# A change to a kernel

A Trainium2 kernel in raw Bass. Each change is traced through the code before it is run; then its result is given, and at the end why.

## The inputs

The reference program's inputs, by name, type and shape:

~~~text
x: float32 [4, 1024, 256]
ctx_768: float32 [4, 64, 192]
L0_xattn_Wq: float32 [256, 256]
L0_xattn_bq: float32 [256]
L0_xattn_Wk: float32 [192, 256]
L0_xattn_bk: float32 [256]
L0_xattn_Wv: float32 [192, 256]
L0_xattn_bv: float32 [256]
L0_ffn_Wg: float32 [8, 256]
L0_ffn_W1: float32 [8, 256, 1024]
L0_ffn_b1: float32 [8, 1024]
L0_ffn_W2: float32 [8, 1024, 256]
L0_ffn_b2: float32 [8, 256]
~~~

## The kernel

This version passes the check below. Parts that the changes do not touch are left out, as marked.

~~~python
from contextlib import ExitStack
import concourse.bass as bass
from concourse import mybir
P = 128
F32 = mybir.dt.float32
F32R = mybir.dt.float32r
BF16 = mybir.dt.bfloat16
F16 = mybir.dt.float16
I32 = mybir.dt.int32
ALU = mybir.AluOpType
ACT = mybir.ActivationFunctionType
AX = mybir.AxisListType
EPS = 1e-5
ROUNDER = 12582912.0
TOP_K = 2
CAP_RATIO = 1.05
def upto(value):
    return max(value, 0) if isinstance(value, int) else value
def xattn_moe(nc, x, ctx, Wq, bq, Wk, bk, Wv, bv, Wg, W1, b1, W2, b2, out):
    B, S, D = x.shape
    T = B * S
    KEYS, CD = ctx.shape[1:]
    E, _, H = W1.shape
    C = int(round(TOP_K * T * CAP_RATIO / E))
    TILES = T // P
    PAIRS = TILES // 2
    PB = PAIRS // B
    KD = D // P
    HC = H // P
    CR = CD - P
    ST = -(-C // P)
    UT = 3
    UE = ST // UT
    LAST = (C - (ST - 1) * P + 1) // 2 * 2
    SLOTS = ST * P
    MOST = SLOTS + C - 1 - ((ST - 1) * P + LAST)
    UNITS = E * UE
    BODY = 2 * UE
    ROW = D + E
    NT = E * ST
    KG = KEYS + E + 1
    XW = ROW + 1
    EW = E + 1
    RW = ROW + 8
    XR = 8
    STEPS = PAIRS + 4
    X1 = 8
    CH = 8
    EARLY = TILES - CH
    assert TILES == 4 * CH
    CHOICES = TOP_K * E
    CHUNKS = TILES // CH
    HALF_ROW = (P - 1) / (2.0 * P)
    assert (ST - 1) * P + LAST <= MOST < SLOTS and CHOICES * TILES == 512 and CHOICES * CH == P and CH * P == 1024 and CHUNKS == 4
    assert KD == 2 and PB == 4 and ST % UT == 0 and UE == 3 and KEYS == 64 and P < CD <= 2 * P and TILES % 2 == 0
    with ExitStack() as stack:
        def sb(name, shape, dt=F32):
            return stack.enter_context(nc.sbuf_tensor(name, shape, dt))
        def sem(name):
            return stack.enter_context(nc.semaphore(name))
        rows_dram = nc.dram_tensor("rows_scratch", (T + P, RW), F32).ap()
        bank = [stack.enter_context(nc.psum_tensor(f"bank{i}", [P, 512], F32)) for i in range(8)]
        ps_xT, ps_score, ps_att, ps_place, ps_table = bank[0], (bank[1], bank[6]), bank[3:5], bank[5], bank[7]
        ps_pT, ps_count, ps_zeros = bank[2][:, 0:P], bank[2][:, P:2 * P], bank[2][:, 2 * P:4 * P]
        ps_up, ps_turn, ps_y = bank[0:3], bank[3:5], bank[5:8]
        ps_back = (ps_y[2], ps_turn[1], ps_turn[0])
        ident = sb("ident", [P, P])
        zeros = sb("zeros", [P, RW])
        b1_sb = sb("b1_sb", [E * HC, P])
        b1T = sb("b1T", [P, E * HC])
        slot_token = sb("slot_token", [P, NT], I32)
        unit_token = sb("unit_token", [P, BODY, UT], I32)
        w1_raw = sb("w1_raw", [P, KD, H])
        w2_raw = sb("w2_raw", [P, HC, D])
        w1_hi, w1_lo = [sb("w1_hi0", [P, KD, H], F32R)], [sb("w1_lo0", [P, KD, H], F32R)]
        w2_hi, w2_lo = [sb("w2_hi0", [P, HC, D], F32R)], [sb("w2_lo0", [P, HC, D], F32R)]
        b2_wide = sb("b2_wide", [P, 2, D])
        trash_gelu = sb("trash_gelu", [P, 1])
        gathered = sb("gathered", [P, 3, UT, RW])
        early = ExitStack()
        def tmp(name, shape, dt=F32):
            return early.enter_context(nc.sbuf_tensor(name, shape, dt))
        iota_odd = tmp("iota_odd", [P, P, CH], F16)
        iota_slot = tmp("iota_slot", [P, TOP_K, P, CH], F16)
        iota_tile = tmp("iota_tile", [P, TOP_K, NT, CH], F16)
        token_in = tmp("token_in", [P, CH])
        token_no = tmp("token_no", [P, TOP_K, TILES], F16)
        expert_no = tmp("expert_no", [P, TOP_K, TILES, E])
        first_slot = tmp("first_slot", [P, TOP_K, TILES, E])
        trash = tmp("trash", [P, 1])
        before = tmp("before", [P, P], BF16)
# ... lines 92 to 152 left out
        slot = tmp("slot", [P, CHUNKS, TOP_K, CH])
        slot_lo = tmp("slot_lo", [P, CHUNKS, TOP_K, CH], F16)
        tile_of = tmp("tile_of", [P, CHUNKS, TOP_K, CH], F16)
        slot_hot = tmp("slot_hot", [P, 2, TOP_K, P, CH], F16)
        tile_hot = tmp("tile_hot", [P, 2, TOP_K, NT, CH], F16)
        tokens_hot = tmp("tokens_hot", [P, 2, TOP_K, NT, CH], F16)
        table = tmp("table", [P, NT])
        table0 = tmp("table0", [P, NT])
        early.close()
        gate_of = sb("gate_of", [P, 3, UT])
        w1_hi.append(sb("w1_hi1", [P, KD, H], F32R))
        w1_lo.append(sb("w1_lo1", [P, KD, H], F32R))
        w2_hi.append(sb("w2_hi1", [P, HC, D], F32R))
        w2_lo.append(sb("w2_lo1", [P, HC, D], F32R))
        in_hi = [sb(f"in_hi{i}", [P, KD, UT * P], F32R) for i in range(2)]
        in_lo = [sb(f"in_lo{i}", [P, KD, UT * P], F32R) for i in range(2)]
        h_f32 = sb("h_f32", [P, 3, UT * P])
        h_hi = [sb(f"h_hi{i}", [P, HC, UT * P], F32R) for i in range(2)]
        h_lo = [sb(f"h_lo{i}", [P, HC, UT * P], F32R) for i in range(2)]
        yT = sb("yT", [P, KD, UT * P])
        y_sum = sb("y_sum", [P, UT, D])
        y_out = sb("y_out", [P, 2, UT, D])
        ctx_in, wk_in, wq_in, wv_in = sem("ctx_in"), sem("wk_in"), sem("wq_in"), sem("wv_in")
        bk_in, bq_in, bv_in, b1_in, wg_in = sem("bk_in"), sem("bq_in"), sem("bv_in"), sem("b1_in"), sem("wg_in")
        consts, routing_consts = sem("consts"), sem("routing_consts")
        zeroed, padded = sem("zeroed"), sem("padded")
        filled = sem("filled")
        prep_pe = sem("prep_pe")
        ctxT_copied, wq_centred, wqT_copied, key_made = sem("ctxT_copied"), sem("wq_centred"), sem("wqT_copied"), sem("key_made")
        wg_centred, small_copied, bq_wide_made, bv_wide_made = sem("wg_centred"), sem("small_copied"), sem("bq_wide_made"), sem("bv_wide_made")
        a_copied, c_copied = sem("a_copied"), sem("c_copied")
        wvT_copied, vg_copied, values_zeroed, values_made = sem("wvT_copied"), sem("vg_copied"), sem("values_zeroed"), sem("values_made")
        pool_waits, act_waits, dve_waits, pe_waits = sem("pool_waits"), sem("act_waits"), sem("dve_waits"), sem("pe_waits")
        x_in = [sem(f"x_in{i}") for i in range(XR)]
# ... lines 187 to 203 left out
        same_choice_made = sem("same_choice_made")
        counts_made, counts_copied, place_made = sem("counts_made"), sem("counts_copied"), sem("place_made")
        iota_scaled = sem("iota_scaled")
        token_no_made = sem("token_no_made")
        tile_hot_made, hot_made, hot_free = sem("tile_hot_made"), sem("hot_made"), sem("hot_free")
        slots_ready = sem("slots_ready")
        w1_in, w2_in = sem("w1_in"), sem("w2_in")
        b2_in = [sem("b2_in0"), sem("b2_in1")]
        w1_hi_made, w1_lo_made, w2_hi_made, w2_lo_made = sem("w1_hi_made"), sem("w1_lo_made"), sem("w2_hi_made"), sem("w2_lo_made")
        rows_in = [sem(f"rows_in{i}") for i in range(3)]
        first_in = [sem(f"first_in{i}") for i in range(UT)]
        gelu_loaded = sem("gelu_loaded")
        unit_token_made, gate_copied = sem("unit_token_made"), sem("gate_copied")
        rows_normed = sem("rows_normed")
        turned, in_hi_made, in_lo_made = sem("turned"), sem("in_hi_made"), sem("in_lo_made")
        up_made, gelu_made, h_hi_made, h_lo_made = sem("up_made"), sem("gelu_made"), sem("h_hi_made"), sem("h_lo_made")
        yT_made, yT_copied = sem("yT_made"), sem("yT_copied")
        down_made, y_summed, y_ready, y_added = sem("down_made"), sem("y_summed"), sem("y_ready"), sem("y_added")
        x_pairs = x.rearrange("b s d -> (b s) d").rearrange("(n t p) d -> n p t d", t=2, p=P)
        out_pairs = out[0:T, :].rearrange("(n t p) d -> n p t d", t=2, p=P)
        rows_pairs = rows_dram[0:T, :].rearrange("(n t p) d -> n p t d", t=2, p=P)
        rows_batches = rows_dram[0:T, :].rearrange("(n t p) d -> n p t d", t=4, p=P)
        w1_view = W1.rearrange("e (k p) h -> e p k h", p=P)
        w2_view = W2.rearrange("e (c p) d -> e p c d", p=P)
        def one(view, i):
            if isinstance(i, int):
                return view[i]
            names = "abc"[:len(view.shape) - 1]
            return view[bass.ds(i, 1)].rearrange(f"o {' '.join(names)} -> (o {names[0]}) {' '.join(names[1:])}")
        def cols(ap, start, size):
            return ap[:, start:start + size] if isinstance(start, int) else ap[:, bass.ds(start, size)]
        def due(s, lag):
            return 0 <= s - lag < PAIRS
        def batch_due(s, lag):
            batch, rest = divmod(s - lag - 4, 2)
            return batch if rest == 0 and 1 <= batch <= TILES // 4 else None
        def routing_due(s, lag):
            chunk, rest = divmod(s - 8 - lag, CH // 2)
            return chunk if rest == 0 and 0 <= chunk < CHUNKS - 1 else None
        def steps_of_part3(eng, step):
            for it in range(UNITS // BODY):
                for u in range(BODY):
                    step(it, u, it == UNITS // BODY - 1)
        def tile_rows(u, j):
            return LAST if u % UE == UE - 1 and j == UT - 1 else P
        def token_rows(u, j):
            return C - (ST - 1) * P if u % UE == UE - 1 and j == UT - 1 else P
        def unit_cols(u):
            return (UT - 1) * P + tile_rows(u, UT - 1)
        def behind_across(it, u):
            return u % UE == 0 and not (it == UNITS // BODY - 1 and u >= UE)
        def is_across(u, last):
            return u % UE == UE - 1 and not last
        assert B == 4
        routed = []
        block = stack.enter_context(nc.Block())
        @block.sync
        def _(sp):
            def load_x(pair, ring):
                sp.dma_start(x_sb[:, ring, :, 0:D], x_pairs[pair]).then_inc(x_in[ring], 16)
            sp.dma_start(ctx_sb[:, :, 0:CD], ctx.rearrange("b k c -> (b k) c").rearrange("(n p) c -> p n c", p=P)).then_inc(ctx_in, 16)
            sp.dma_start(wk_sb[:, 0, 0:D], Wk[0:P, :]).then_inc(wk_in, 16)
            sp.dma_start(wk_sb[0:CR, 1, 0:D], Wk[P:CD, :]).then_inc(wk_in, 16)
            sp.dma_start(wg_sb[:], Wg).then_inc(wg_in, 16)
# ... lines 268 to 275 left out
            def load_w1(e):
                sp.dma_start(w1_raw[:], one(w1_view, e)).then_inc(w1_in, 16)
            def load_w2(e):
                sp.dma_start(w2_raw[:], one(w2_view, e)).then_inc(w2_in, 16)
            def load_b2(e, ring):
                sp.dma_start(b2_wide[:, ring], (b2[e:e + 1] if isinstance(e, int) else b2[bass.ds(e, 1)]).to_broadcast([P, D])).then_inc(b2_in[ring], 16)
            def store_rows(batch):
                sp.wait_ge(rows_gated, batch)
                sp.wait_ge(shift2_made, 2 * batch)
                first = 2 * (batch - 1) % X1
                sp.dma_start(rows_batches[batch - 1][:, :, D:RW], x1[:, first:first + 2, :, D:RW].rearrange("p n t d -> p (n t) d")).then_inc(rows_stored[first // 2], 16)
# ... lines 287 to 301 left out
            def step3(it, u, last):
# ... lines 303 to 305 left out
                if u % UE == 0:
                    sp.wait_ge(w1_hi_made, 4 * e + 4)
                    sp.wait_ge(w1_lo_made, 4 * e + 4)
                    load_w1(e + 1)
                    sp.wait_ge(w2_hi_made, 4 * e + 4)
                    sp.wait_ge(w2_lo_made, 4 * e + 4)
                    load_w2(e + 1)
                    sp.wait_ge(y_summed, UT * UE * e + UT)
                    load_b2(e + 1, (u // UE + 1) % 2)
            sp.wait_ge(rows_in[1], 16 * UT)
            steps_of_part3(sp, step3)
            sp.wait_ge(y_added, 16 * (UT * UNITS + 2 * UT))
        @block.gpsimd
        def _(pool):
            n = 0
            def const(ins):
                nonlocal n
                n += 1
                ins.then_inc(consts, 1)
# ... lines 325 to 333 left out
            def routing_constants(part):
# ... lines 335 to 338 left out
                if part == 1:
                    pool.wait_ge(filled, 2)
                    pool.tensor_scalar(first_slot[:, 0], expert_no[:, 0], 1.0, -HALF_ROW, ALU.mult, ALU.add).then_inc(routing_consts, 1)
                    pool.tensor_scalar(first_slot[:, 1], expert_no[:, 1], 1.0, HALF_ROW - (C - 1.0) / P, ALU.mult, ALU.add).then_inc(routing_consts, 1)
                if part == 2:
                    pool.iota(iota_odd[:], [[2, P], [0, CH]], base=1 - P, channel_multiplier=0, **small).then_inc(routing_consts, 1)
# ... lines 345 to 348 left out
                if part == 4:
                    pool.wait_ge(routing_consts, 3)
                    for k in range(TOP_K):
                        for c in range(CHUNKS):
                            pool.tensor_scalar(token_no[:, k, CH * c:CH * (c + 1)], token_in[:], 2.0 ** (c - 1 - 8 * k), 0.0, ALU.mult, ALU.add).then_inc(token_no_made, 1)
                    pool.tensor_scalar(trash[:], trash[:], 2.0 ** -13, 0.0, ALU.mult, ALU.add).then_inc(routing_consts, 1)
                    pool.memset(ones_bf[:], 1.0).then_inc(routing_consts, 1)
                    pool.memset(before[:], 1.0 / P).then_inc(filled, 1)
# ... lines 357 to 368 left out
            def step1(s):
                if due(s, 1):
# ... lines 371 to 373 left out
                    if p > 1:
                        pool.wait_ge(scores_read, p - 1)
                    pool.tensor_scalar(var1[:, r], ssq[:, r], 1.0, EPS, ALU.mult, ALU.add).then_inc(var1_made, 1)
                    pool.wait_ge(var1_made, p + 1)
                    pool.tensor_tensor(rstd1[:, r], var1[:, r], minus_half[:], ALU.pow).then_inc(rstd1_made, 1)
                if due(s, 4):
# ... lines 380 to 382 left out
                    pool.tensor_scalar(var2[:, r], ssq2[:, r], 1.0, EPS, ALU.mult, ALU.add)
                    pool.tensor_scalar(nmean2[:, r], x1[:, p % X1, :, ROW], float(D) ** 0.5, 0.0, ALU.mult, ALU.add).then_inc(var2_made, 1)
                    pool.wait_ge(var2_made, p + 1)
                    pool.tensor_tensor(x1[:, p % X1, :, XW], var2[:, r], minus_half[:], ALU.pow).then_inc(rstd2_made, 1)
# ... lines 387 to 390 left out
            def scale_logits(batch):
                first, cut = 2 * (batch - 1) % X1, slice(4 * (batch - 1), 4 * batch)
                pool.wait_ge(gsub_made, batch)
                pool.wait_ge(rstd2_made, 2 * batch)
                pool.tensor_tensor(glog[:, cut].rearrange("p (n t) e -> p n t e", t=2), gsub[:, cut].rearrange("p (n t) e -> p n t e", t=2),
                                   x1[:, first:first + 2, :, XW:XW + 1].to_broadcast([P, 2, 2, E]), ALU.mult).then_inc(glog_made, 1)
# ... lines 397 to 401 left out
            def unit_tokens(it, u):
                unit, index = BODY * it + u, u % BODY
                pool.tensor_copy(unit_token[:, index], cols(slot_token, UT * unit, UT)).then_inc(unit_token_made, 1)
            def gather(it, u, j):
                ring, index, n_rows = u % 3, u % BODY, tile_rows(u, j)
                if j == 0:
                    pool.wait_ge(unit_token_made, BODY * it + u + 1)
                    pool.sem_inc(pool_waits, 1)
                pool.indirect_dma_start(
                    gathered[0:n_rows, ring, j, :], None, rows_dram[:, :],
                    bass.IndirectOffsetOnAxis(ap=unit_token[0:n_rows, index, j:j + 1], axis=0),
                ).then_inc(rows_in[ring], 16)
# ... lines 414 to 419 left out
            for u in range(3):
                for j in range(UT):
                    n_rows = tile_rows(u, j)
                    pool.indirect_dma_start(
                        gathered[0:n_rows, u, j, :], None, rows_dram[:, :],
                        bass.IndirectOffsetOnAxis(ap=slot_token[0:n_rows, UT * u + j:UT * u + j + 1], axis=0),
                    ).then_inc(rows_in[u] if u else first_in[j], 16)
            for u in range(3):
                unit_tokens(0, u)
            def tokens_of(it, u):
                unit = BODY * it + u
                pool.wait_ge(turned, unit - 2)
                pool.wait_ge(gate_copied, unit - 2)
                unit_tokens(it, u)
# ... lines 434 to 436 left out
            def step3(it, u, last):
# ... lines 438 to 441 left out
                for j in range(UT):
                    if more:
                        gather(it, u + 4, j)
                    n_rows, tile = token_rows(u, j), UT * unit + j
                    pool.wait_ge(y_ready, tile + UT + 1)
                    pool.wait_ge(y_added, 16 * (tile + 2 * UT))
                    pool.sem_inc(pool_waits, 1)
                    pool.indirect_dma_start(
# ... lines 450 to 454 left out
        def _(act):
# ... lines 456 to 463 left out
            for k in range(KD):
                act.activation(bq_wide[:, k], ones[:], ACT.Copy, scale=bq_sb[:, k:k + 1]).then_inc(bq_wide_made, 1)
            act.wait_ge(bv_in, 16)
            for k in range(KD):
                act.activation(bv_wide[:, k], ones[:], ACT.Copy, scale=bv_col[:, k:k + 1]).then_inc(bv_wide_made, 1)
            act.wait_ge(routing_consts, 1)
            for k in range(TOP_K):
                act.activation(iota_slot[:, k], iota_odd[:], ACT.Copy, scale=(0.5 / P, -0.5 / P)[k]).then_inc(iota_scaled, 1)
            def w1_high(e, par, b):
                w1h, raw = (a[:].rearrange("p k (b h) -> p (k b) h", b=2) for a in (w1_hi[par], w1_raw))
                act.copy(w1h[:, b], raw[:, b]).then_inc(w1_hi_made, 1)
            def w2_high(e, par, b):
                w2h, raw = (a[:].rearrange("p (b c) d -> p b (c d)", b=4) for a in (w2_hi[par], w2_raw))
                act.copy(w2h[:, b], raw[:, b]).then_inc(w2_hi_made, 1)
            def copy_counts(chunk):
                act.wait_ge(counts_made, chunk + 1)
                act.copy(tile_counts[:, P * chunk:P * (chunk + 1)], ps_count).then_inc(counts_copied, 1)
            def gate_exp(batch):
                act.wait_ge(glog_made, batch)
                cut = slice(4 * (batch - 1), 4 * batch)
                act.activation(gexp[:, cut], glog[:, cut], ACT.Exp).then_inc(gexp_made, 1)
            def step1(s):
                if due(s, 3):
                    p = s - 3
                    act.wait_ge(pT_made, p + 1)
                    if p > 1:
                        act.wait_ge(att_made, p - 1)
                    act.copy(pT[:, p % 2], ps_pT).then_inc(pT_copied, 1)
                if due(s, 1):
                    p = s - 1
                    act.wait_ge(scores_made, p + 1)
                    act.copy(x_sb[:, p % XR, :, D:XW], ps_score[p % 2][:, 0:2 * KG].rearrange("p (t c) -> p t c", t=2)[:, :, KEYS:KG]).then_inc(xg_copied, 1)
                if due(s, 0):
                    act.wait_ge(xT_made, s + 1)
                    if s > 1:
                        act.wait_ge(scores_made, s - 1)
                    act.copy(xT[:, s % 2], ps_xT[:].rearrange("p (k t) -> p k t", k=KD)).then_inc(xT_copied, 1)
                if due(s, 1):
                    p = s - 1
# ... lines 503 to 543 left out
            def normalise(it, u, j):
                ring, m = u % 3, tile_rows(u, j)
                act.wait_ge(rows_in[ring], 16 * UT * (2 * it + u // 3 + (ring > 0)))
                act.sem_inc(act_waits, 1)
                act.activation(gathered[0:m, ring, j, 0:D], gathered[0:m, ring, j, 0:D], ACT.Identity, scale=gathered[0:m, ring, j, XW:XW + 1], bias=gathered[0:m, ring, j, ROW:XW]).then_inc(rows_normed, 1)
            def input_high(it, u):
                unit, N = BODY * it + u, unit_cols(u)
                for k in range(KD):
                    act.wait_ge(turned, unit + 1)
                    act.wait_ge(up_made, upto(HC * (unit - 1) + 1))
                    act.copy(in_hi[u % 2][:, k, 0:N], ps_turn[k][:, 0:N]).then_inc(in_hi_made, 1)
            def gelu(it, u, c):
                unit, N = BODY * it + u, unit_cols(u)
                e, chunk = 2 * it + u // UE, HC * u + c
                n = HC * unit + c
                act.wait_ge(up_made, n + 2)
                act.wait_ge(h_lo_made, upto(n - 2))
                act.sem_inc(act_waits, 1)
                act.activation(h_f32[:, chunk % 3, 0:N], ps_up[chunk % 3][:, 0:N], ACT.Gelu, bias=cols(b1T, HC * e + c, 1)).then_inc(gelu_made, 1)
# ... lines 563 to 572 left out
            def copy_across(it, u, half):
                e, N = 2 * it + u // UE, unit_cols(u)
                act.wait_ge(yT_made, KD * e + half + 1)
                act.copy(yT[:, half, 0:N], ps_y[half][:, 0:N]).then_inc(yT_copied, 1)
            def scale(it, u, j):
                unit, m = BODY * it + u, tile_rows(u, j)
                act.wait_ge(y_added, 16 * (UT * unit + j + 1))
                act.wait_ge(y_summed, UT * (unit + 1) + j + 1)
                act.sem_inc(act_waits, 1)
                act.activation(y_out[0:m, u % 2, j], y_sum[0:m, j], ACT.Copy, scale=gate_of[0:m, u % 3, j:j + 1]).then_inc(y_ready, 1)
            def step3(it, u, last):
                unit = BODY * it + u
# ... lines 585 to 632 left out
        def _(dve):
# ... lines 634 to 646 left out
            dve.wait_ge(wg_in, 16)
            dve.tensor_reduce(wg_mean[:, 0:1], wg_sb[:], AX.X, ALU.add).then_inc(wg_centred, 1)
            dve.wait_ge(wg_centred, 1)
            dve.tensor_scalar(wg_mean[:, 1:2], wg_mean[:, 0:1], 1.0 / D, None, ALU.mult).then_inc(wg_centred, 1)
            dve.wait_ge(wg_centred, 2)
            dve.tensor_scalar(wg_mid[:], wg_sb[:], wg_mean[:, 1:2], None, ALU.subtract).then_inc(wg_centred, 1)
            dve.wait_ge(prep_pe, 2)
            dve.tensor_reduce(wq_mean[:, 0], bank[1][:].rearrange("p (k i) -> p k i", k=KD), AX.X, ALU.add).then_inc(wq_centred, 1)
            dve.wait_ge(wq_centred, 1)
            dve.tensor_scalar(wq_mean[:, 1], wq_mean[:, 0], 1.0 / D, None, ALU.mult).then_inc(wq_centred, 1)
            dve.wait_ge(wq_centred, 2)
            for k in range(KD):
                dve.tensor_scalar(wqT[:, k], bank[1][:, k * D:(k + 1) * D], wq_mean[:, 1, k:k + 1], None, ALU.subtract).then_inc(wqT_copied, 1)
            dve.wait_ge(bk_in, 16)
            for k in range(KD):
                dve.wait_ge(prep_pe, 3 + k)
                dve.tensor_scalar(keyT[:, k], bank[2 + k][:, 0:B * KEYS], bk_sb[:, k:k + 1], float(D) ** -0.5, ALU.add, ALU.mult).then_inc(key_made, 1)
            dve.wait_ge(prep_pe, 5)
            g_ps = bank[0][:, E * HC:E * HC + KD * E]
# ... lines 666 to 668 left out
            dve.wait_ge(consts, 1)
            dve.tensor_reduce(same_choice[:], ident[:].rearrange("p (k t e) -> p k e t", k=TOP_K, t=CH), AX.X, ALU.add).then_inc(same_choice_made, 1)
            for k in range(KD):
                dve.wait_ge(prep_pe, 6 + k)
                dve.tensor_copy(a_sb[:, k, :, 0:KEYS], bank[5 + k][:, 0:B * KEYS].rearrange("p (b i) -> p b i", b=B)).then_inc(a_copied, 1)
            def key_biases():
                dve.wait_ge(prep_pe, 8)
                dve.tensor_copy(c_sb[:], bank[7][:, 0:B * KEYS]).then_inc(c_copied, 1)
            def value_weights():
                dve.wait_ge(prep_pe, 9)
                dve.tensor_copy(wvT[:], bank[3][:].rearrange("p (k i) -> p k i", k=KD)).then_inc(wvT_copied, 1)
            def value_gates():
                dve.wait_ge(prep_pe, 10)
                dve.wait_ge(wv_in, 48)
                dve.tensor_copy(wv_sb[:, :, D:XW], bank[4][:, 0:2 * EW].rearrange("p (n e) -> p n e", n=2)).then_inc(vg_copied, 1)
                dve.tensor_copy(bv_sb[:, D:XW], bank[4][:, 2 * EW:3 * EW]).then_inc(vg_copied, 1)
            def values(two):
                dve.wait_ge(prep_pe, 11 + two)
                dve.wait_ge(vg_copied, 2)
                dve.wait_ge(values_zeroed, 1)
                for b in (2 * two, 2 * two + 1):
                    made = slice(b % 2 * KEYS, (b % 2 + 1) * KEYS)
                    for t in range(2):
                        dve.tensor_tensor(v_sb[t * KEYS:(t + 1) * KEYS, b, t], bank[5 + 2 * two][made, 0:XW], bv_sb[made], ALU.add).then_inc(values_made, 1)
            n = 0
            def then(ins, meanwhile=lambda: None):
                nonlocal n
                n += 1
                ins.then_inc(route, 1)
                meanwhile()
                dve.wait_ge(route, n)
            def by_chunk(ap, c0, c1):
                return ap[:, CH * c0:CH * c1].rearrange("p (c t) e -> p c t e", t=CH)
            def by_row(ap, c0, c1):
                return ap[:, CH * c0:CH * c1].rearrange("p (c t) e -> p c (t e)", t=CH)
            def wide(ap):
                return ap.rearrange("p c (t o) -> p c t o", o=1).to_broadcast([*ap.shape, E])
            def choose_first(c0, c1, meanwhile=lambda: None):
                first, starts = choice[:, c0:c1, 0], by_chunk(first_slot[:, 0], c0, c1)
                then(dve.scalar_tensor_tensor(out=by_row(same, c0, c1), in0=by_row(gsub, c0, c1), scalar=0.0, in1=by_row(first_slot[:, 0], c0, c1), op0=ALU.is_equal, op1=ALU.mult))
                then(dve.tensor_reduce(first, by_chunk(same, c0, c1), AX.X, ALU.min))
                then(dve.tensor_tensor(hot[:, c0:c1, 0], starts, wide(first), ALU.is_equal), meanwhile)
                then(dve.scalar_tensor_tensor(out=by_row(rest, c0, c1), in0=hot[:, c0:c1, 0].rearrange("p c t e -> p c (t e)"), scalar=-3.0e38, in1=by_row(gsub, c0, c1), op0=ALU.mult, op1=ALU.add))
            def choose_second(c0, c1, meanwhile=lambda: None):
                some, left, most = by_chunk(same, c0, c1), by_chunk(rest, c0, c1), best[:, c0:c1]
                second, starts = choice[:, c0:c1, 1], by_chunk(first_slot[:, 1], c0, c1)
                then(dve.tensor_reduce(most, left, AX.X, ALU.max))
                then(dve.tensor_tensor(some, left, wide(most), ALU.is_equal), meanwhile)
                then(dve.tensor_tensor(some, some, starts, ALU.mult))
                then(dve.tensor_reduce(second, some, AX.X, ALU.max))
                then(dve.tensor_tensor(hot[:, c0:c1, 1], starts, wide(second), ALU.is_equal))
            def slots(c0, c1, meanwhile=lambda: None):
                def flat(ap):
                    return ap[:, c0:c1].rearrange("p c k t -> p (c k t)")
                dve.wait_ge(place_made, c1)
                then(dve.tensor_tensor(picked[:, c0:c1].rearrange("p c k t e -> p (c k t e)"), ps_place[:, P * c0:P * c1], hot[:, c0:c1].rearrange("p c k t e -> p (c k t e)"), ALU.mult), meanwhile)
                then(dve.tensor_reduce(count[:, c0:c1].rearrange("p c k t -> p (c k) t"), picked[:, c0:c1].rearrange("p c k t e -> p (c k) t e"), AX.X, ALU.add))
                then(dve.scalar_tensor_tensor(out=flat(slot), in0=flat(count), scalar=float(MOST) / P, in1=flat(choice), op0=ALU.min, op1=ALU.add))
                then(dve.tensor_scalar(flat(tile_of), flat(slot), ROUNDER, -ROUNDER, ALU.add, ALU.add))
                then(dve.tensor_tensor(flat(slot_lo), flat(slot), flat(tile_of), ALU.subtract))
            def of_chunk(row, chunk, size):
                return over(row[:, CH * chunk:CH * (chunk + 1)], size)
            def over(row, size):
                return row.rearrange("p (o n) -> p o n", o=1).to_broadcast([P, size, CH])
            def tile_ones(chunk, k):
                if chunk > 1:
                    dve.wait_ge(hot_free, 2 * (chunk - 2) + k + 1)
                dve.tensor_tensor(tile_hot[:, chunk % 2, k], iota_tile[:, k], over(tile_of[:, chunk, k], NT), ALU.is_equal).then_inc(tile_hot_made, 1)
            def slot_ones(chunk, k):
                dve.tensor_tensor(slot_hot[:, chunk % 2, k], iota_slot[:, k], over(slot_lo[:, chunk, k], P), ALU.is_equal)
            def tile_numbers(chunk, k):
                dve.wait_ge(tile_hot_made, 2 * chunk + k + 1)
                dve.tensor_tensor(tokens_hot[:, chunk % 2, k], tile_hot[:, chunk % 2, k], of_chunk(token_no[:, k], chunk, NT), ALU.mult).then_inc(hot_made, 1)
            def one_hots(chunk, k):
                tile_ones(chunk, k)
                slot_ones(chunk, k)
                tile_numbers(chunk, k)
            def gate_max(batch, logits):
                r = batch % 2
                dve.tensor_reduce(gmax[:, r], logits, AX.X, ALU.max).then_inc(gmax_made, 1)
            def gate_sub(batch, logits):
                r, cut = batch % 2, slice(4 * (batch - 1), 4 * batch)
                dve.wait_ge(gmax_made, batch)
                dve.tensor_tensor(gsub[:, cut], logits, gmax[:, r].rearrange("p (t o) -> p t o", o=1).to_broadcast([P, 4, E]), ALU.subtract).then_inc(gsub_made, 1)
            def gate_sum(batch):
                dve.wait_ge(gexp_made, batch)
                dve.tensor_reduce(gsum[:, batch % 2], gexp[:, 4 * (batch - 1):4 * batch], AX.X, ALU.add).then_inc(gsum_made, 1)
            def gate_inverse(batch):
                dve.wait_ge(gsum_made, batch)
                dve.reciprocal(ginv[:, batch % 2], gsum[:, batch % 2]).then_inc(ginv_made, 1)
            def gate_rows(batch):
                first = 2 * (batch - 1) % X1
                dve.wait_ge(ginv_made, batch)
                dve.wait_ge(glog_made, batch)
                inv = ginv[:, batch % 2].rearrange("p (t o) -> p t o", o=1).to_broadcast([P, 4, E])
                dve.tensor_tensor(x1[:, first:first + 2, :, D:ROW].rearrange("p n t e -> p (n t) e"), gexp[:, 4 * (batch - 1):4 * batch], inv, ALU.mult).then_inc(rows_gated, 1)
            def gate_logits(batch):
                first = 2 * (batch - 1) % X1
                return x1[:, first:first + 2, :, D:ROW].rearrange("p n t e -> p (n t) e")
# ... lines 768 to 848 left out
            one_hots(chunk, 1)
            first, cut = 2 * (last - 2) % X1, slice(4 * (last - 2), 4 * last)
            dve.wait_ge(gexp_made, last)
            dve.tensor_reduce(gsum_two[:], gexp[:, cut], AX.X, ALU.add).then_inc(gsum_made, 2)
            dve.wait_ge(gsum_made, last)
            dve.reciprocal(ginv_two[:], gsum_two[:]).then_inc(ginv_made, 2)
            dve.wait_ge(ginv_made, last)
            inv = ginv_two[:].rearrange("p (t o) -> p t o", o=1).to_broadcast([P, 8, E])
            dve.tensor_tensor(x1[:, first:first + 4, :, D:ROW].rearrange("p n t e -> p (n t) e"), gexp[:, cut], inv, ALU.mult).then_inc(rows_gated, 2)
            def w1_low(e, par, b):
                w1h, w1l, raw = (a[:].rearrange("p k (b h) -> p (k b) h", b=2) for a in (w1_hi[par], w1_lo[par], w1_raw))
                dve.wait_ge(w1_hi_made, 4 * e + b + 1)
                dve.tensor_tensor(w1l[:, b], raw[:, b], w1h[:, b].bitcast(F32), ALU.subtract).then_inc(w1_lo_made, 1)
            def w2_low(e, par, b):
                w2h, w2l, raw = (a[:].rearrange("p (b c) d -> p b (c d)", b=4) for a in (w2_hi[par], w2_lo[par], w2_raw))
                dve.wait_ge(w2_hi_made, 4 * e + b + 1)
                dve.tensor_tensor(w2l[:, b], raw[:, b], w2h[:, b].bitcast(F32), ALU.subtract).then_inc(w2_lo_made, 1)
            dve.wait_ge(hot_free, TOP_K * CHUNKS)
            then(dve.tensor_copy(table[:], ps_table[:, NT:2 * NT]))
            then(dve.scalar_tensor_tensor(out=table0[:], in0=ps_table[:, 0:NT], scalar=trash[:], in1=table[:], op0=ALU.max, op1=ALU.max))
            dve.tensor_scalar(slot_token[:], table0[:].bitcast(I32), 13, 2 * T - 1, ALU.logical_shift_right, ALU.bitwise_and).then_inc(slots_ready, 1)
            for b in range(4):
                w1_low(0, 0, b)
            for b in range(4):
                w2_low(0, 0, b)
            def input_low(it, u):
                unit, N, ring = BODY * it + u, unit_cols(u), u % 3
                e = 2 * it + u // UE
                for k in range(KD):
                    dve.wait_ge(in_hi_made, KD * unit + k + 1)
                    dve.tensor_tensor(in_lo[u % 2][:, k, 0:N], ps_turn[k][:, 0:N], in_hi[u % 2][:, k, 0:N].bitcast(F32), ALU.subtract).then_inc(in_lo_made, 1)
                gate = gathered[:, ring, :, D + e:D + e + 1] if isinstance(e, int) else gathered[:, ring, :, bass.ds(D + e, 1)]
                dve.wait_ge(y_ready, upto(UT * (unit - 2) + 1))
                dve.tensor_copy(gate_of[:, ring], gate.rearrange("p j o -> p (j o)")).then_inc(gate_copied, 1)
            def hidden_high(it, u, c):
                unit, N, chunk = BODY * it + u, unit_cols(u), HC * u + c
                dve.wait_ge(gelu_made, HC * unit + c + 1)
                dve.tensor_copy(h_hi[u % 2][:, c, 0:N], h_f32[:, chunk % 3, 0:N]).then_inc(h_hi_made, 1)
            def hidden_low(it, u, c):
                unit, N, chunk = BODY * it + u, unit_cols(u), HC * u + c
                dve.wait_ge(h_hi_made, HC * unit + c + 1)
                dve.tensor_tensor(h_lo[u % 2][:, c, 0:N], h_f32[:, chunk % 3, 0:N], h_hi[u % 2][:, c, 0:N].bitcast(F32), ALU.subtract).then_inc(h_lo_made, 1)
            def add_bias(it, u, j, across=False):
                unit, par, m = BODY * it + u, (u // UE) % 2, tile_rows(u, j)
                tile = UT * unit + j
                if u % UE == 0 and j == 0:
                    dve.wait_ge(b2_in[par], 16 * (it + 1))
                dve.wait_ge(down_made, tile + 2)
                dve.wait_ge(y_ready, tile + 1)
                dve.tensor_tensor(y_sum[0:m, j], (ps_back if across else ps_y)[j][0:m, 0:D], b2_wide[0:m, par], ALU.add).then_inc(y_summed, 1)
            input_low(0, 0)
            for c in range(HC):
                if c == HC // 2:
                    input_low(0, 1)
                hidden_high(0, 0, c)
                if c:
                    hidden_low(0, 0, c - 1)
            hidden_low(0, 0, HC - 1)
            def step3(it, u, last):
                unit, e, par = BODY * it + u, 2 * it + u // UE, (u // UE + 1) % 2
                more = not last or u + 1 < BODY
                if more:
# ... lines 911 to 940 left out
        def _(pe):
# ... lines 942 to 973 left out
            def key_biases():
                pe.wait_ge(bq_wide_made, KD)
                for h in range(KD):
                    ins = pe.matmul(bank[7][:, 0:B * KEYS], bq_wide[:, h, :], keyT[:, h, :], start=(h == 0), stop=(h == KD - 1))
                ins.then_inc(prep_pe, 1)
            def value_weights():
                pe.wait_ge(wv_in, 48)
                for h in range(KD):
                    for c in range(2):
                        ins = pe.transpose(bank[3][:, (2 * h + c) * P:(2 * h + c + 1) * P], wv_sb[:, c, h * P:(h + 1) * P], ident[:])
                ins.then_inc(prep_pe, 1)
            def value_gates():
                pe.wait_ge(wvT_copied, 1)
                pe.wait_ge(bv_wide_made, KD)
                pe.wait_ge(padded, 4)
                for c in range(2):
                    for h in range(KD):
                        pe.matmul(bank[4][:, c * EW:(c + 1) * EW], wvT[:, h, c * P:(c + 1) * P], wgT[:, h, :], start=(h == 0), stop=(h == KD - 1))
                for h in range(KD):
                    ins = pe.matmul(bank[4][:, 2 * EW:3 * EW], bv_wide[:, h, :], wgT[:, h, :], start=(h == 0), stop=(h == KD - 1))
                ins.then_inc(prep_pe, 1)
            def values(two):
                if two == 0:
                    pe.wait_ge(vg_copied, 2)
                    pe.wait_ge(c_copied, 1)
                    pe.wait_ge(a_copied, KD)
                for c in range(2):
                    ins = pe.matmul(bank[5 + 2 * two][:, 0:XW], ctxT[:, c, two * P:(two + 1) * P], wv_sb[:, c, :], start=(c == 0), stop=(c == 1))
                ins.then_inc(prep_pe, 1)
            def keep_warm(n):
                for _ in range(n):
                    pe.matmul(ps_zeros, zeros_bf[:, 0:P], zeros_bf[:, 0:2 * P], start=True, stop=True)
# ... lines 1006 to 1065 left out
            def rank_in_tile(c0, c1):
                pe.matmul(ps_place[:, P * c0:P * c1], before[:], hot[:, c0:c1].rearrange("p c k t e -> p (c k t e)"), start=False, stop=False, skip_group_check=True)
            def count_tiles(chunk):
                return pe.matmul(ps_count, hot[:, chunk].rearrange("p k t e -> p (k t e)"), ones_bf[:], start=True, stop=True)
            def add_earlier(chunk):
                return pe.matmul(ps_place[:, P * chunk:], tile_counts[:, P * chunk:P * (chunk + 1)], later[:, 0:P * (CHUNKS - chunk)], start=False, stop=False, skip_group_check=True)
            def add_to_table(chunk, k):
                pe.wait_ge(hot_made, 2 * chunk + k + 1)
                for n in range(CH):
                    ins = pe.matmul(ps_table[:, k * NT:(k + 1) * NT], slot_hot[:, chunk % 2, k, :, n], tokens_hot[:, chunk % 2, k, :, n], start=False, stop=(chunk == CHUNKS - 1 and n == CH - 1), skip_group_check=True)
                ins.then_inc(hot_free, 1)
            def count_chunk(chunk):
                pe.wait_ge(route, routed[chunk])
                pe.wait_ge(counts_copied, chunk)
                count_tiles(chunk).then_inc(counts_made, 1)
                rank_in_tile(chunk, chunk + 1)
            def place_chunk(chunk):
                pe.wait_ge(counts_copied, chunk + 1)
                add_earlier(chunk).then_inc(place_made, 1)
# ... lines 1085 to 1093 left out
            def turn(it, u):
                unit, ring = BODY * it + u, u % 3
                pe.wait_ge(rows_normed, UT * (unit + 1))
                pe.wait_ge(in_lo_made, KD * unit)
                if u % UE == UE - 1:
                    pe.wait_ge(y_summed, UT * (unit - 1))
                for k in range(KD):
                    for j in range(UT):
                        m = tile_rows(u, j)
                        ins = pe.transpose(ps_turn[k][:, j * P:j * P + m], gathered[0:m, ring, j, k * P:(k + 1) * P], ident[0:m, 0:m])
                ins.then_inc(turned, 1)
# ... lines 1105 to 1122 left out
            def down(it, u, part):
                unit, e, par = BODY * it + u, 2 * it + u // UE, (u // UE) % 2
                if u % UE == 0 and part == 0:
                    pe.wait_ge(w2_hi_made, 4 * e + 4)
                    pe.wait_ge(w2_lo_made, 4 * e + 4)
                for q in range(UT * part, UT * (part + 1)):
                    j, c = q // HC, q % HC
                    m = tile_rows(u, j)
                    to = ps_y[j][0:m, 0:D]
                    if c == 0 and not behind_across(it, u):
                        pe.wait_ge(y_summed, UT * unit + j + 1)
                    elif c == 0 and j == UT - 1:
                        pe.wait_ge(y_summed, UT * unit + 1)
                    if j == 0:
                        pe.wait_ge(h_lo_made, HC * unit + c + 1)
                    hi, lo = (h[u % 2][:, c, j * P:j * P + m] for h in (h_hi, h_lo))
                    pe.matmul(to, hi, w2_hi[par][:, c, :], start=(c == 0), stop=False)
                    pe.matmul(to, hi, w2_lo[par][:, c, :], start=False, stop=False)
                    ins = pe.matmul(to, lo, w2_hi[par][:, c, :], start=False, stop=(c == HC - 1))
                    if c == HC - 1:
                        ins.then_inc(down_made, 1)
            def down_across(it, u, part):
                unit, N, e, par = BODY * it + u, unit_cols(u), 2 * it + u // UE, (u // UE) % 2
                for q in range(KD * part, KD * (part + 1) if part < HC - 2 else KD * HC):
                    half, c = q // HC, q % HC
                    to, cut = ps_y[half][:, 0:N], slice(half * P, (half + 1) * P)
                    if c == 0:
                        pe.wait_ge(y_summed, UT * unit + half + 1)
                    if half == 0:
                        pe.wait_ge(h_lo_made, HC * unit + c + 1)
                    hi, lo = (h[u % 2][:, c, 0:N] for h in (h_hi, h_lo))
                    pe.matmul(to, w2_hi[par][:, c, cut], hi, start=(c == 0), stop=False)
                    pe.matmul(to, w2_lo[par][:, c, cut], hi, start=False, stop=False)
                    ins = pe.matmul(to, w2_hi[par][:, c, cut], lo, start=False, stop=(c == HC - 1))
                    if c == HC - 1:
                        ins.then_inc(yT_made, 1)
            def turn_back(it, u):
                unit, e = BODY * it + u, 2 * it + u // UE
                pe.wait_ge(yT_copied, KD * (e + 1))
                pe.wait_ge(y_summed, UT * (unit + 1))
                pe.wait_ge(in_lo_made, KD * (unit + 3))
                for j in range(UT):
                    m = tile_rows(u, j)
                    for half in range(KD):
                        ins = pe.transpose(ps_back[j][0:m, half * P:(half + 1) * P], yT[:, half, j * P:j * P + m], ident[:])
                    ins.then_inc(down_made, 1)
# ... lines 1169 to 1206 left out
_INS = ["x", "ctx_768", "L0_xattn_Wq", "L0_xattn_bq", "L0_xattn_Wk", "L0_xattn_bk", "L0_xattn_Wv", "L0_xattn_bv",
        "L0_ffn_Wg", "L0_ffn_W1", "L0_ffn_b1", "L0_ffn_W2", "L0_ffn_b2"]
def kernel(**inputs):
# ... lines 1210 to 1215 left out
    for name in _INS:
        a = _np.ascontiguousarray(inputs[name])
        arrays[f"in_{name}_dram"] = a
        args.append(nc.dram_tensor(f"in_{name}_dram", a.shape, _mybir.dt.from_np(a.dtype), kind="ExternalInput").ap())
    B, S, D = inputs["x"].shape
    args.append(nc.dram_tensor("out_0_dram", (B * S + P, D), _mybir.dt.float32, kind="ExternalOutput").ap())
# ... lines 1222 to 1225 left out
~~~

## The check

Each version is built for the chip and then run in the instruction-level simulator with its race detector on. The run must end, and the outputs must be finite and agree with the reference within bounds. A version can fail by a data race, a semaphore race, a deadlock, NaN or inf, wrong values, a read of memory that it has not written, or a refusal by the build. The simulator fills memory that was never written with NaN and refuses most reads of bytes that still belong to an earlier tile.

## Change 1, to the kernel above

~~~diff
--- before.py
+++ after.py
@@ -73,7 +73,7 @@
         w1_raw = sb("w1_raw", [P, KD, H])
         w2_raw = sb("w2_raw", [P, HC, D])
         w1_hi, w1_lo = [sb("w1_hi0", [P, KD, H], F32R)], [sb("w1_lo0", [P, KD, H], F32R)]
-        w2_hi, w2_lo = [sb("w2_hi0", [P, HC, D], F32R)], [sb("w2_lo0", [P, HC, D], F32R)]
+        w2_both = [sb("w2_both0", [P, HC, 2, D], F32R)]
         b2_wide = sb("b2_wide", [P, 2, D])
         trash_gelu = sb("trash_gelu", [P, 1])
         gathered = sb("gathered", [P, 3, UT, RW])
@@ -162,8 +162,8 @@
         gate_of = sb("gate_of", [P, 3, UT])
         w1_hi.append(sb("w1_hi1", [P, KD, H], F32R))
         w1_lo.append(sb("w1_lo1", [P, KD, H], F32R))
-        w2_hi.append(sb("w2_hi1", [P, HC, D], F32R))
-        w2_lo.append(sb("w2_lo1", [P, HC, D], F32R))
+        w2_both.append(sb("w2_both1", [P, HC, 2, D], F32R))
+        w2_hi, w2_lo = [w[:, :, 0] for w in w2_both], [w[:, :, 1] for w in w2_both]
         in_hi = [sb(f"in_hi{i}", [P, KD, UT * P], F32R) for i in range(2)]
         in_lo = [sb(f"in_lo{i}", [P, KD, UT * P], F32R) for i in range(2)]
         h_f32 = sb("h_f32", [P, 3, UT * P])
@@ -171,6 +171,7 @@
         h_lo = [sb(f"h_lo{i}", [P, HC, UT * P], F32R) for i in range(2)]
         yT = sb("yT", [P, KD, UT * P])
         y_sum = sb("y_sum", [P, UT, D])
+        y_part = sb("y_part", [P, D])
         y_out = sb("y_out", [P, 2, UT, D])
         ctx_in, wk_in, wq_in, wv_in = sem("ctx_in"), sem("wk_in"), sem("wq_in"), sem("wv_in")
         bk_in, bq_in, bv_in, b1_in, wg_in = sem("bk_in"), sem("bq_in"), sem("bv_in"), sem("b1_in"), sem("wg_in")
@@ -213,6 +214,7 @@
         rows_in = [sem(f"rows_in{i}") for i in range(3)]
         first_in = [sem(f"first_in{i}") for i in range(UT)]
         gelu_loaded = sem("gelu_loaded")
+        y_parted = sem("y_parted")
         unit_token_made, gate_copied = sem("unit_token_made"), sem("gate_copied")
         rows_normed = sem("rows_normed")
         turned, in_hi_made, in_lo_made = sem("turned"), sem("in_hi_made"), sem("in_lo_made")
@@ -252,6 +254,8 @@
             return (UT - 1) * P + tile_rows(u, UT - 1)
         def behind_across(it, u):
             return u % UE == 0 and not (it == UNITS // BODY - 1 and u >= UE)
+        def turned_units(it, u):
+            return min((BODY * it + u) // UE, 2 * (UNITS // BODY - 1))
         def is_across(u, last):
             return u % UE == UE - 1 and not last
         assert B == 4
@@ -473,8 +477,8 @@
                 w1h, raw = (a[:].rearrange("p k (b h) -> p (k b) h", b=2) for a in (w1_hi[par], w1_raw))
                 act.copy(w1h[:, b], raw[:, b]).then_inc(w1_hi_made, 1)
             def w2_high(e, par, b):
-                w2h, raw = (a[:].rearrange("p (b c) d -> p b (c d)", b=4) for a in (w2_hi[par], w2_raw))
-                act.copy(w2h[:, b], raw[:, b]).then_inc(w2_hi_made, 1)
+                two = slice(2 * b, 2 * b + 2)
+                act.copy(w2_hi[par][:, two], w2_raw[:, two]).then_inc(w2_hi_made, 1)
             def copy_counts(chunk):
                 act.wait_ge(counts_made, chunk + 1)
                 act.copy(tile_counts[:, P * chunk:P * (chunk + 1)], ps_count).then_inc(counts_copied, 1)
@@ -860,9 +864,9 @@
                 dve.wait_ge(w1_hi_made, 4 * e + b + 1)
                 dve.tensor_tensor(w1l[:, b], raw[:, b], w1h[:, b].bitcast(F32), ALU.subtract).then_inc(w1_lo_made, 1)
             def w2_low(e, par, b):
-                w2h, w2l, raw = (a[:].rearrange("p (b c) d -> p b (c d)", b=4) for a in (w2_hi[par], w2_lo[par], w2_raw))
+                two = slice(2 * b, 2 * b + 2)
                 dve.wait_ge(w2_hi_made, 4 * e + b + 1)
-                dve.tensor_tensor(w2l[:, b], raw[:, b], w2h[:, b].bitcast(F32), ALU.subtract).then_inc(w2_lo_made, 1)
+                dve.tensor_tensor(w2_lo[par][:, two], w2_raw[:, two], w2_hi[par][:, two].bitcast(F32), ALU.subtract).then_inc(w2_lo_made, 1)
             dve.wait_ge(hot_free, TOP_K * CHUNKS)
             then(dve.tensor_copy(table[:], ps_table[:, NT:2 * NT]))
             then(dve.scalar_tensor_tensor(out=table0[:], in0=ps_table[:, 0:NT], scalar=trash[:], in1=table[:], op0=ALU.max, op1=ALU.max))
@@ -895,7 +899,12 @@
                     dve.wait_ge(b2_in[par], 16 * (it + 1))
                 dve.wait_ge(down_made, tile + 2)
                 dve.wait_ge(y_ready, tile + 1)
-                dve.tensor_tensor(y_sum[0:m, j], (ps_back if across else ps_y)[j][0:m, 0:D], b2_wide[0:m, par], ALU.add).then_inc(y_summed, 1)
+                if across:
+                    dve.tensor_tensor(y_sum[0:m, j], ps_back[j][0:m, 0:D], b2_wide[0:m, par], ALU.add).then_inc(y_summed, 1)
+                else:
+                    dve.tensor_tensor(y_part[0:m], ps_y[j][0:m, D:2 * D], b2_wide[0:m, par], ALU.add).then_inc(y_parted, 1)
+                    dve.wait_ge(y_parted, tile - UT * turned_units(it, u) + 1)
+                    dve.tensor_tensor(y_sum[0:m, j], ps_y[j][0:m, 0:D], y_part[0:m], ALU.add).then_inc(y_summed, 1)
             input_low(0, 0)
             for c in range(HC):
                 if c == HC // 2:
@@ -1136,8 +1145,7 @@
                     if j == 0:
                         pe.wait_ge(h_lo_made, HC * unit + c + 1)
                     hi, lo = (h[u % 2][:, c, j * P:j * P + m] for h in (h_hi, h_lo))
-                    pe.matmul(to, hi, w2_hi[par][:, c, :], start=(c == 0), stop=False)
-                    pe.matmul(to, hi, w2_lo[par][:, c, :], start=False, stop=False)
+                    pe.matmul(ps_y[j][0:m, :], hi, w2_both[par][:, c].rearrange("p n d -> p (n d)"), start=(c == 0), stop=False)
                     ins = pe.matmul(to, lo, w2_hi[par][:, c, :], start=False, stop=(c == HC - 1))
                     if c == HC - 1:
                         ins.then_inc(down_made, 1)
~~~

### Trace

1. The hunks, in order.
 - `w2_hi0`/`w2_lo0` become one tensor `w2_both0 [P, HC, 2, D]` F32R.
 - After `early.close()`, `w2_both1` replaces the second pair. `w2_hi`, `w2_lo` become lists of views `w[:, :, 0]` and `w[:, :, 1]`.
 - `y_part [P, D]` is added between `y_sum` and `y_out`, and semaphore `y_parted` is added.
 - `turned_units(it, u)` is a new count.
 - `w2_high` (ScalarE) and `w2_low` (VectorE) index chunks `2*b:2*b+2`.
 - `add_bias` splits its non-across case into two VectorE adds through `y_part`.
 - `down` merges two matmuls into one with 512 output columns over a whole bank 5, 6 or 7.

2. Shapes. `CHOICES * CH == P` and `CH * P == 1024` give CH=8, CHOICES=16, E=8, TILES=32, T=4096. KD=2 gives D=256. C = round(2·4096·1.05/8) = 1075, ST=9, UE=3, UNITS=24, BODY=6, so `it` runs 0..3. LAST = (1075−1024+1)//2·2 = 52. Per partition, `w2_both` is HC·2·256·4 bytes, exactly the old pair's sum.

3. Do the `w2_high` blocks cover the same chunks? The old form split HC into four blocks of HC/4 chunks; the new one takes 0:2, 2:4, 4:6, 6:8. These agree when HC=8 (H=1024). The input list fixes H: `L0_ffn_W1` is [8, 256, 1024]. HC=8 is the usual 4·D width and fits everything printed; with HC=4 the block b=2 would be outside the tensor.

4. Are the views legal and complete? `w2_hi[par][:, two]` is [P, 2, D] with chunk step 512 elements and unit inner step; partitions come from dim 0. `w2_raw[:, two]` is also [P, 2, D]. The low half reads `w2_hi[...].bitcast(F32)`, same element size, after `dve.wait_ge(w2_hi_made, 4 * e + b + 1)`. Both VectorE inputs start at partition 0. ScalarE block b+1 and VectorE block b touch different chunks, and hi and lo bytes of one chunk are disjoint, so interleaving adds no overlap.

5. Who writes the wide operand before its read? `w2_both[par][:, c].rearrange("p n d -> p (n d)")` is 512 adjacent elements: 256 hi, then 256 lo. In `down`, `u % UE == 0 and part == 0` waits both `w2_hi_made` and `w2_lo_made` at 4e+4, hence all chunks, both halves. Later units of the same expert follow in PE order. `down_across` still indexes `w2_hi[par][:, c, cut]`, valid on a three-dimensional view.

6. Is the matmul within limits? The moving operand is 128×512, and the output is 512 fp32, 2 KiB, one bank, which the Trainium skill (TensorE and PSUM pages) gives as the maximum. Stationary columns are m = 128 or 52.

7. Accumulation over one tile, c = 0..7. At c=0 the wide matmul with `start=True` clears the bank's bits on the quadrants written and overwrites 512 columns. The narrow `lo` matmul, `start=False`, adds on 0:256. At c=1..7 the wide one adds on all 512, the narrow one on 0:256. Left half: hi·Whi + lo·Whi. Right half: hi·Wlo. With b2 added, their sum is the former three-term result. A tile's `start` cannot clear another tile's group, since each j has its own bank, even when a part ends inside j.

8. The right half never sees `stop=True`; only the narrow last matmul carries it. The PSUM page of the Trainium skill says `last_mm` has no observable effect. The last wide matmul precedes the narrow one, and matmuls complete in program order, so `ins.then_inc(down_made, 1)` on the narrow one covers both halves. Whether the check accepts a sub-range closing the group is not shown by any line; nothing printed opposes it.

9. Does the wider write hit columns somebody still needs? Bank 7: `ps_table` uses 2·72 = 144 columns, read into `table` and `table0` before `slots_ready`, which the gathers need. Banks 5 and 6 held `ps_place` and scores, read earlier in the same chain. In steady state, non-behind tiles wait `y_summed >= UT * unit + j + 1`. The wait in `scale` implies a pre-increment of three, so this means tile j of unit−1 is summed.

10. After an across unit, for example unit 3 behind unit 2: `ps_y[0]`, `ps_y[1]` held yT in 0:N with N=308. They are read by `copy_across`, and `turn_back` waits `yT_copied`. The old `down` already overwrote columns 0:256 of that data and needed the same order; the newly touched columns up to 308 belong to the same ScalarE read. Bank 7, being `ps_back[0]`, waits `y_summed, UT * unit + 1`, the sum of unit 2's tile 0. The `step3` order is left out, but the change moves no call.

11. Is the bank released too early now that it is read twice? The first add reads D:2D and increments `y_parted`; the second reads 0:D and increments `y_summed`. PE waits on `y_summed` only, and the second add is issued after the wait for the first. Both reads are finished by then. The b2 reload, gated on `y_summed`, likewise follows the first add's read of `b2_wide`.

12. Operand rules: each add has exactly one PSUM input and one SBUF input. The VectorE page warns that same-engine read-after-write needs a semaphore; `dve.wait_ge(y_parted, ...)` supplies it for `y_part`.

13. Values of `y_parted`. Across units are 2, 5, 8, 11, 14, 17; in the last iteration none.
 - Unit 0, tile 0: turned 0, wait 1; increments so far 1.
 - Unit 3, tile 9: min(3//3, 6)=1, wait 9−3+1=7; six earlier increments plus this one make 7.
 - Unit 16, tile 48: turned 5, wait 34; 33 earlier plus 1.
 - Unit 18, tile 54: turned 6, wait 37; 36+1.
 - Unit 20, a non-across unit in the last iteration, tile 60: turned 6, wait 43; 42+1.
 - Unit 23, tile 71: min(7,6)=6, wait 54; 18 units·3 = 54.
 Every wait equals the exact count, so it neither hangs nor passes early. Only VectorE increments this semaphore.

14. `y_part` has one buffer. Can tile j+1's first add write it while tile j's second add still reads it? Both are on VectorE. The PSUM and TensorE pages give strict FIFO, and by the VectorE page an unheld next instruction may start earlier than the drain. Each add reads its element stream in order, and the follower's write at an element must first pass the same eight-stage pipe behind the predecessor's read. The hazard is write-after-read only; the write-after-write pair is separated by the `y_parted` wait. The page's measured staleness concerns read-after-write, not this direction. How the race detector treats this pair is not shown, so some doubt stays.

15. Is `y_part` the same size for m=52? The write and read both use `[0:m]`, so unwritten rows are never read.

16. Space. `y_part` adds 1 KiB. With HC=8 the printed late tensors come to roughly 110 KiB over about 62 KiB of printed persistent ones, well below 208 KiB. `y_part` and the moved `y_out` may overlie early tensors, but the first `add_bias` follows `down_made`, `gelu_made` and the gathers, which descend from the early work of PE, ScalarE, Pool and the stores.

17. Weighing. No fault was established. The riskiest new access is the read of `ps_y[j][0:m, D:2*D]`, closed by `dve.wait_ge(down_made, tile + 2)` on a matmul that completes after the wide one. Remaining doubts are the unstopped half and the single `y_part` buffer. The forecast is a pass.

Verdict before the run: it passes the check (chance of passing: 77 in 100).

### Result

The version failed with a data race.

~~~text
RaceCondition: Single-core race (core 0)
WRITE(y_part) without proper synchronization with prior op READ(y_part) which is DVE instruction #846, but this WRITE is only synchronized with DVE instructions through #845.
Prior Instruction I-5087 : DVE TensorTensor wait:S[y_parted]>=45 out=[dt.float32@y_sum_set+512:[[768, 52], [1, 256]]] in=[dt.float32@bank7_set:[[512, 52], [1, 256]], dt.float32@y_part_set:[[256, 52], [1, 256]]] op=AluOpType.add  update:S[y_summed]++1
Current Instruction I-5092 : DVE TensorTensor wait:S[y_ready]>=64 out=[dt.float32@y_part_set:[[256, 128], [1, 256]]] in=[dt.float32@bank5_set+256:[[512, 128], [1, 256]], dt.float32@b2_wide_set+256:[[512, 128], [1, 256]]] op=AluOpType.add  update:S[y_parted]++1
~~~

## Trying a fix

The prior instruction's `wait:S[y_parted]>=45` fits tile 62 (62 - 18 + 1): the second add of unit 20, j=2, reading 52 rows of `y_part`. The current instruction's `S[y_ready]>=64` fits tile 63: the first add of unit 21, rewriting the one `y_part`. With the three initial counts, `y_ready` at 64 covers tiles only up to 60, and the `y_parted` wait proves the first add of tile 62 complete, not its second. Step 14 let queue order stand for this write-after-read. The new single `y_part` set it off; elsewhere a left-out wait likely intervenes. A repair can make every first add wait for the preceding sum. `y_summed` already counts it: three initial counts plus `tile` sums, across ones included, give `tile + UT`. Placed in `add_bias`, this covers every tile.

~~~diff
--- before.py
+++ after.py
@@ -903,4 +903,5 @@
                     dve.tensor_tensor(y_sum[0:m, j], ps_back[j][0:m, 0:D], b2_wide[0:m, par], ALU.add).then_inc(y_summed, 1)
                 else:
+                    dve.wait_ge(y_summed, tile + UT)
                     dve.tensor_tensor(y_part[0:m], ps_y[j][0:m, D:2 * D], b2_wide[0:m, par], ALU.add).then_inc(y_parted, 1)
                     dve.wait_ge(y_parted, tile - UT * turned_units(it, u) + 1)
~~~

For tile 63 the new wait is `y_summed >= 66`, reached only when the second add of tile 62 completes, so `y_part` is free. Tile 0 waits for 3, the initial counts that `scale` needs as well. The awaited sums precede each wait on VectorE, so no cycle arises if the left-out initial counts come early. No memory is added. A later fault in units 21 to 23 could still show; a pass is likely. Chance of passing: 90 in 100.

The patched version passed the check.

The run confirms that the added wait on `y_summed` closes the reported race and that no other failure shows in the check; the patched version was not run on a chip. It cures the fault and keeps the merged matmul. That a left-out wait likely protects the earlier pairs remains a guess at left-out lines.

## Why change 1 failed

The rule that decides comes from the message: queue order on VectorE does not count as order for a write after a read. Before the change there was no `y_part`: one add read the bank and the bias and wrote `y_sum`, whose reuse the `y_ready` wait covers. Why earlier pairs were not reported first is not settled, since VectorE's `step3` is partly left out.

Harm on a chip is unclear. The Trainium skill calls VectorE strict FIFO and measures stale data for read-after-write. It also says an instruction that is not held starts before the drain ends.

The trace in hindsight. Step 14 went wrong. It asked the right question about the single `y_part`, then closed it with "the follower's write at an element must first pass the same eight-stage pipe". That is an argument about the datapath, while the check asks for a semaphore path. It noted that the detector's treatment was "not shown" and still weighed the pair as safe.

The printed waits leave the pair open; the three initial counts of `y_summed` and `y_ready` are inferred from them, since the lines that would add these counts are left out. PE's `down` waits `y_summed, UT * unit + j + 1`, which proves tile − 3, as does `y_ready, tile + 1`; `b2_in[par]` counts only loads of the bias. The read's own increment, on `y_summed`, is awaited by no printed VectorE line of the failing version before the overwrite.

Step 17 repeats the error by naming the PSUM read of `D:2*D` as the riskiest access.

Step 8's doubt about the half without `stop=True` is resolved: the patched version keeps those matmuls and passes. The counts in step 13 hold on recount.

To carry over. When a change adds a single scratch buffer rewritten by the same VectorE for each tile, find its last reader and compute whether a wait before the next write, directly or through a chain of other waits, or an explicit drain, proves that reader complete; under this race detector, queue order on VectorE does not close a write-after-read.
